# A change to a kernel

A Trainium2 kernel in raw Bass. Each change is traced through the code before it is run; then its result is given, and at the end why.

## The inputs

From the reference program:

~~~python
kernel_name = 'mk_seq_postln_d1_jaxref_r4_aea2b0'
~~~

The reference program's inputs, by name, type and shape:

~~~text
L0_attn_x: float32 [8, 512, 256]
L0_attn_w_down_q: float32 [128, 256]
L0_attn_w_down_kv: float32 [128, 256]
L0_attn_w_up_q: float32 [1024, 128]
L0_attn_w_up_k: float32 [1024, 128]
L0_attn_w_up_v: float32 [1024, 128]
L0_attn_w_out: float32 [256, 1024]
L0_attn_ln_scale: float32 [256]
L0_attn_ln_bias: float32 [256]
L0_ffn_w1_w: float32 [1024, 256]
L0_ffn_w1_s: float32 [1024]
L0_ffn_w2_w: float32 [1024, 256]
L0_ffn_w2_s: float32 [1024]
L0_ffn_h1_w: float32 [1024, 1024]
L0_ffn_h1_s: float32 [1024]
L0_ffn_h2_w: float32 [1024, 1024]
L0_ffn_h2_s: float32 [1024]
L0_ffn_w3_w: float32 [256, 1024]
L0_ffn_w3_s: float32 [256]
~~~

## The kernel

This version passes the check below. Parts that the changes do not touch are left out, as marked.

~~~python
from contextlib import ExitStack
import numpy as np
import concourse.bass as bass
from concourse import mybir
F32 = mybir.dt.float32
F32R = mybir.dt.float32r
I32 = mybir.dt.int32
ACT = mybir.ActivationFunctionType
ALU = mybir.AluOpType
AX = mybir.AxisListType
P = 128
NB, S, D = 8, 512, 256
H, DH = 16, 64
L = 128
F = 1024
TT = S // P
DT = D // P
FT = F // P
NG, GH = 4, 4
HP = H // 2
EPS = 1e-5
RSQRT_MAGIC = 1597463007.0
NEWTON = 3
LN_STEPS = 2 * TT + 2 + 4 * NEWTON + TT
PROLOGUE = ([("hT", 0), ("hT", 1), ("c", 0), ("c", 1)] + [("v", t, 0) for t in range(TT)]
            + [("qk", w, e, g) for g in range(2) for w in range(2) for e in range(2)])
PER_SEQ = {"hT": DT, "c": 2, "v": 2 * TT, "qk": 4 * NG, "rb": HP, "ot": DT, "ob": TT // 2}
def nth(b, key):
    what = key[0]
    at = {"v": lambda t, half: TT * half + t, "qk": lambda w, e, g: 4 * g + 2 * w + e}.get(what, lambda i: i)(*key[1:])
    return PER_SEQ[what] * b + (at + 1)
def qk(w, g):
    return [("qk", w, 0, g), ("qk", w, 1, g)]
SCHED = [
    ([], [("rb", 7)], [("oh", 0, 0), ("oh", 0, 1)]),
    ([("oh", 0, 2)], [("ot", 0)], [("oh", 1, 0), ("oh", 1, 1)]),
    ([("oh", 1, 2), ("ot", 1)], [("rb", 0)], []),
    ([], [("ob", 0)], [("ob", 1)]),
    (qk(0, 2), [("rb", 1)], []),
    (qk(1, 2), [("v", 0, 1)], [("v", 1, 1)]),
    ([("v", 2, 1)], [("rb", 2)], [("v", 3, 1)]),
    (qk(0, 3), [], []),
    (qk(1, 3), [("rb", 3)], [("hT", 0)]),
    ([("hT", 1)], [("c", 0)], [("c", 1)]),
    ([], [("rb", 4)], [("v", 0, 0)]),
    (qk(0, 0), [("v", 1, 0)], []),
    (qk(1, 0), [("rb", 5)], [("v", 2, 0)]),
    ([("v", 3, 0)], [], []),
    (qk(0, 1), [("rb", 6)], []),
    (qk(1, 1), [], []),
]
STEP = {
    "pe": "S0 T0 T1 m0 S1 V0 T2 m1 V1 T3 V2 m2 V3",
    "act": "C H0 H1 m0 E0 H2 m1 H3 E1 m2 R",
    "dve": "W X0 L0 l L1 I m0 l X1 L2 l m1 L3 l m2",
    "pool": "A R",
}
NPLACE = 3
OT = 4
LN_PIECE = 3
LN1_STEP, LN2_STEP = 5, 4
LN1_STEP, LN2_STEP = 1, 4
LN2_STORE, XR_LOAD = 7, 8
OF_PREV = [("rb", 7)] + [("oh", d, i) if i < 3 else ("ot", d) for d in range(2) for i in range(4)] + [("ob", 0), ("ob", 1)]
OF_NEXT = PROLOGUE
LAST_USE = [key for places in SCHED for place in places for key in place][-1]
SLOTS = 2 * GH
QK_READS = 4
WF_AT, WF_COLS = [], 0
for _cols in (DT * F, DT * F, FT * F, FT * F, FT * D):
    WF_AT.append((WF_COLS, _cols))
    WF_COLS += _cols
LO_MASK = 0xFFF
CHECKS = 8
CHUNK = WF_COLS // (NB * CHECKS)
NBK, NWH = 4, 4
BACK = TT // 2
def build(nc, x, w_dn, w_upq, w_upk, w_upv, w_o, ln_sb, rope, wf, s1, s2, sh1, sh2, s3, out):
    x1_dram = nc.dram_tensor("x1_dram", (NB, P, TT * D), F32, kind="Internal").ap()
    ident_sem = nc.alloc_semaphore("ident_built")
    with ExitStack() as keep:
        ident = keep.enter_context(nc.sbuf_tensor("ident", [P, P], F32))
        low_bits = keep.enter_context(nc.sbuf_tensor("low_bits", [P, CHUNK], I32))
        attention(nc, x, w_dn, w_upq, w_upk, w_upv, w_o, ln_sb, rope, x1_dram, ident, ident_sem, wf, low_bits)
        ffn(nc, x1_dram, wf, s1, s2, sh1, sh2, s3, out, ident, low_bits)
def layernorm(nc, dve, rows, dst, stats, mv, ve, y, t, chain, base):
    n = [0]
    wait_for = [0]
    def link(op, *args, last=False):
        if wait_for[0]:
            dve.wait_ge(chain, base + wait_for[0])
            wait_for[0] = 0
        op(*args).then_inc(chain, 1)
        n[0] += 1
        if last:
            wait_for[0] = n[0]
# ... lines 97 to 106 left out
    for _ in range(NEWTON):
# ... lines 108 to 114 left out
def all_of(steps):
    for _ in steps:
        pass
def attention(nc, x, w_dn, w_upq, w_upk, w_upv, w_o, ln_sb, rope, x1_dram, ident, ident_built, wf, low_bits):
    with ExitStack() as ctx:
        def sb(name, shape, dt=F32):
            return ctx.enter_context(nc.sbuf_tensor(name, shape, dt))
        def psum(name, shape):
            return ctx.enter_context(nc.psum_tensor(name, shape, F32))
        def sem(name):
            return ctx.enter_context(nc.semaphore(name))
        wdn = sb("wdn", [P, DT, 2 * L])
        wqk_hi = sb("wqk_hi", [P, 2, H * DH], F32R)
        wqk_lo = sb("wqk_lo", [P, 2, H * DH], F32R)
        wv_hi = sb("wv_hi", [P, H * DH], F32R)
        wv_lo = sb("wv_lo", [P, H * DH], F32R)
        wo = sb("wo", [P, HP, D])
        lnsb = sb("lnsb", [P, 2, DT])
        cs = sb("cs", [P, 2, S])
        xn = sb("xn", [P, TT, D])
        xr = sb("xr", [P, TT, D])
        c_hi = sb("c_hi", [P, 2, S], F32R)
        c_lo = sb("c_lo", [P, 2, S], F32R)
        rq = sb("rq", [P, 2, S])
        rm = sb("rm", [P, 3, S])
        hl = sb("hl", [P, 2, 2, S], F32R)
        q_st = sb("q_st", [P, SLOTS, S], F32R)
        k_st = sb("k_st", [P, SLOTS, 2, S], F32R)
        v_st = sb("v_st", [P, TT, H, 2 * DH], F32R)
        ex = sb("ex", [P, 2, TT, S])
        pt_hi = sb("pt_hi", [P, 2, S], F32R)
        pt_lo = sb("pt_lo", [P, 2, S], F32R)
        ua = sb("ua", [P, S])
        ub = sb("ub", [P, S])
        at = sb("at", [P, HP, S])
        negmax = sb("negmax", [P, 2, TT])
        rsum = sb("rsum", [P, H, TT])
        rinv = sb("rinv", [P, H, TT])
        rinv_b = sb("rinv_b", [P, TT, 2, DH])
        ln_t = [sb(f"ln_{n}", s) for n, s in (("st", [P, TT, 6]), ("mv", [P, TT, 2]), ("ve", [P, TT]),
                                              ("y", [P, TT]), ("t", [P, TT]))]
        hT = sb("hT", [P, DT, S])
        chunk = sb("chunk", [P, CHUNK], I32)
        raw = at
        ps_s = psum("ps_s", [P, TT, S])
        ps_t = psum("ps_t", [P, 2, S])
        ps_v = psum("ps_v", [P, S])
        ps_m = psum("ps_m", [P, S])
        w_loaded = sem("w_loaded")
        up_loaded = [sem(f"up{i}_loaded") for i in range(3)]
        w_hi_done = sem("w_hi_done")
        w_lo_done = sem("w_lo_done")
        xn_loaded = sem("xn_loaded")
        xr_loaded = sem("xr_loaded")
        ln1_chain = sem("ln1_chain")
        ln2_chain = sem("ln2_chain")
        x1_stored = sem("x1_stored")
        ready = {what: sem(f"{what}_ready") for what in PER_SEQ}
        done = {what: sem(f"{what}_done") for what in PER_SEQ}
        c_hi_done = sem("c_hi_done")
        v_hi_done = sem("v_hi_done")
        rope_mul = sem("rope_mul")
        rope_add = sem("rope_add")
        rope_hi = sem("rope_hi")
        rope_lo = sem("rope_lo")
        parked = sem("parked")
        placed = [[sem(f"placed_{n}{s}") for s in range(2)] for n in "qk"]
        s_ready = sem("s_ready")
        max_done = sem("max_done")
        exp_done = sem("exp_done")
        t_ready = sem("t_ready")
        pt_hi_done = sem("pt_hi_done")
        pt_lo_done = sem("pt_lo_done")
        pv_done = sem("pv_done")
        pv_copied = sem("pv_copied")
        u_summed = sem("u_summed")
        rinv_done = sem("rinv_done")
        rinv_b_done = sem("rinv_b_done")
        chunk_loaded = sem("chunk_loaded")
        chunk_seen = sem("chunk_seen")
        park = [[nc.dram_tensor(f"park_{n}{i}", (P, 4 * S), F32, kind="Internal").ap() for i in range(2)] for n in "qk"]
        x_v = x.rearrange("b (t p) d -> b p t d", p=P)
        wf_chunks = wf.rearrange("p (c n) -> c p n", n=CHUNK).bitcast(I32)
        x1_v = x1_dram.rearrange("b p (t d) -> b p t d", t=TT)
        def seqs(eng, body, prologue, epilogue):
            prologue()
            body(0, first=True)
            with eng.Fori(1, NB - 1) as b:
                body(b)
            body(NB - 1, last=True)
            epilogue()
        def keys(h, place, first, last):
            for key in SCHED[h][place]:
                of = -1 if key in OF_PREV else 1 if key in OF_NEXT else 0
                if not (first and of < 0) and not (last and of > 0):
                    yield key, of
        block = ctx.enter_context(nc.Block())
        @block.sync
        def _(sp):
            def moves(b, w, g):
                sp.wait_ge(rope_lo, 2 * NG * b + (2 * g + w + 1))
                spot = park[w][g % 2]
                sp.dma_start(spot, hl[:].rearrange("p e a s -> p (e a s)").bitcast(F32)).then_inc(parked, 16)
                sp.wait_ge(parked, 32 * NG * b + 16 * (2 * g + w + 1))
                s0 = GH * (g % 2)
                blocks = spot.rearrange("(j r) (e a s) -> a e r j s", j=GH, a=2, e=2)
                both = spot.rearrange("(j r) (e z) -> e r j z", j=GH, e=2)
                for half in range(2):
                    for e in range(2):
                        r0 = 64 * half + 32 * e
                        if w == 0:
                            sp.dma_start(q_st[r0:r0 + 32, s0:s0 + GH, :].bitcast(F32),
                                         blocks[half, e]).then_inc(placed[w][g % 2], 16)
                        else:
                            sp.dma_start(k_st[r0:r0 + 32, s0:s0 + GH].rearrange("r j a s -> r j (a s)").bitcast(F32),
                                         both[e]).then_inc(placed[w][g % 2], 16)
            def load_xn(b):
                sp.dma_start(xn[:], x_v[b]).then_inc(xn_loaded, 16)
            def load_xr(b):
                sp.dma_start(xr[:], x_v[b]).then_inc(xr_loaded, 16)
            def prologue():
                sp.dma_start(xn[:], x_v[0]).then_inc(xn_loaded, 16)
                sp.dma_start(lnsb[:], ln_sb).then_inc(w_loaded, 16)
                sp.dma_start(wdn[:], w_dn.rearrange("(k p) n -> p k n", p=P)).then_inc(w_loaded, 16)
                for i, w in enumerate((w_upq, w_upk, w_upv)):
                    sp.dma_start(raw[:, 2 * i:2 * i + 2, :], w.rearrange("p (a s) -> p a s", s=S)).then_inc(up_loaded[i], 16)
                sp.dma_start(cs[:], rope).then_inc(w_loaded, 16)
                sp.dma_start(wo[:], w_o.rearrange("(k p) n -> p k n", p=P)).then_inc(w_loaded, 16)
                load_xr(0)
                sp.wait_ge(done["hT"], DT)
                load_xn(1)
                for g in range(2):
                    for w in range(2):
                        moves(0, w, g)
            def store_x1(b):
                sp.wait_ge(ln2_chain, LN_STEPS * (b + 1))
                sp.dma_start(x1_v[b], xr[:]).then_inc(x1_stored, 16)
            def body(b, first=False, last=False):
                for h in range(H):
                    if h % (H // CHECKS) == 0:
                        i = h // (H // CHECKS)
                        sp.wait_ge(chunk_seen, CHECKS * b + (i + 1))
                        sp.dma_start(chunk[:], wf_chunks[CHECKS * b + i]).then_inc(chunk_loaded, 16)
                    if h == 0 and not last and not first:
                        sp.wait_ge(done["hT"], DT * b + DT)
                        load_xn(b + 1)
                    if h == LN2_STORE and not first:
                        store_x1(b - 1)
                    if h == XR_LOAD and not first:
                        sp.wait_ge(x1_stored, 16 * b)
                        load_xr(b)
                    for place in range(NPLACE):
                        for key, of in keys(h, place, first, last):
                            if key[0] == "qk" and key[2] == 1:
                                moves(b + of, key[1], key[3])
            def epilogue():
                store_x1(NB - 1)
                sp.wait_ge(x1_stored, 16 * NB)
            seqs(sp, body, prologue, epilogue)
        @block.tensor
        def _(pe):
            before = [None]
            def misc(b, key):
                what = key[0]
                if what in ("oh", "ot"):
                    d = key[1]
                    i = OT - 1 if what == "ot" else key[2]
                    if what == "oh" and i == 0:
                        pe.wait_ge(done[before[0][1][0]], nth(*before[0]))
                        pe.wait_ge(done["rb"], HP * b + HP)
                    for p in range(HP // OT * i, HP // OT * (i + 1)):
                        ins = nc.tensor.matmul(ps_m[:], wo[:, p, d * P:(d + 1) * P], at[:, p, :],
# ... lines 287 to 291 left out
                if before[0]:
                    pe.wait_ge(done[before[0][1][0]], nth(*before[0]))
                before[0] = (b, key)
                what = key[0]
# ... lines 296 to 299 left out
                elif what == "c":
                    pe.wait_ge(done["hT"], DT * b + DT)
                    for k in range(DT):
                        ins = nc.tensor.matmul(ps_m[:], wdn[:, k, key[1] * L:(key[1] + 1) * L], hT[:, k, :],
                                               start=k == 0, stop=k == DT - 1)
                elif what == "v":
                    pe.wait_ge(done["c"], 2 * b + 2)
                    t, half = key[1], key[2]
                    lhs = (c_hi, c_hi, c_lo)
# ... lines 309 to 312 left out
                elif what == "qk":
                    pe.wait_ge(done["c"], 2 * b + 2)
                    w, e, g = key[1:]
                    col = (2 * g + e) * P
# ... lines 317 to 327 left out
                elif what == "ob":
                    pe.wait_ge(done["ot"], DT * b + DT)
                    for i in range(2):
                        t = 2 * key[1] + i
# ... lines 332 to 335 left out
            def scores(b, h, pair):
                slot, g = h % SLOTS, h // GH
                if pair == 0 and h % GH == 0:
                    for w in range(2):
                        pe.wait_ge(placed[w][g % 2], 16 * QK_READS * (NG // 2 * b + (g // 2 + 1)))
                if h > 0:
                    pe.wait_ge(exp_done, TT * H * b + TT * (h - 1) + 2 * pair + 2)
# ... lines 343 to 350 left out
            def transposes(b, h, kt):
                n = TT * h + kt
                if kt == 0:
                    pe.wait_ge(exp_done, TT * H * b + TT * (h + 1))
                if n >= 2:
                    pe.wait_ge(pt_lo_done, TT * H * b + n - 1)
                for t in range(TT):
                    ins = nc.tensor.transpose(ps_t[:, kt % 2, t * P:(t + 1) * P], ex[:, h % 2, t, kt * P:(kt + 1) * P], ident[:])
                ins.then_inc(t_ready, 1)
            def values(b, h, kt):
                if kt == 0:
                    pe.wait_ge(pv_copied, H * b + h)
                    if h == 0:
                        pe.wait_ge(done["v"], 2 * TT * b + TT)
                    if h == H // 2:
                        pe.wait_ge(done["v"], 2 * TT * b + 2 * TT)
                pe.wait_ge(pt_lo_done, TT * H * b + TT * h + kt + 1)
                nc.tensor.matmul(ps_v[:], v_st[:, kt, h, :], pt_hi[:, kt % 2, :], start=kt == 0, stop=False)
                nc.tensor.matmul(ps_v[:], v_st[:, kt, h, :], pt_lo[:, kt % 2, :], start=False,
                                 stop=kt == TT - 1).then_inc(pv_done, 1)
            def prologue():
                pe.wait_ge(ident_built, 2)
                pe.wait_ge(w_loaded, 64)
                pe.wait_ge(w_lo_done, 3)
                for key in PROLOGUE:
                    misc(0, key)
                scores(0, 0, 0)
                scores(0, 0, 1)
            def body(b, first=False, last=False):
                if not first:
                    before[0] = (b, LAST_USE)
                def place(h, i):
                    for key, of in keys(h, i, first, last):
                        misc(b + of, key)
                def next_scores(h, pair):
                    if h + 1 < H:
                        scores(b, h + 1, pair)
                    elif not last:
                        scores(b + 1, 0, pair)
                for h in range(H):
                    for tok in STEP["pe"].split():
                        i = int(tok[1])
                        {"S": lambda: next_scores(h, i), "T": lambda: transposes(b, h, i), "m": lambda: place(h, i),
                         "V": lambda: values(b, h, i)}[tok[0]]()
            def epilogue():
                for key in OF_PREV:
                    misc(NB - 1, key)
            seqs(pe, body, prologue, epilogue)
        @block.scalar
        def _(act):
            def exps(b, h, pair):
                act.wait_ge(max_done, 2 * H * b + (2 * h + pair + 1))
                for t in (2 * pair, 2 * pair + 1):
                    nc.scalar.activation(ex[:, h % 2, t, :], ps_s[:, t, :], ACT.Exp, bias=negmax[:, h % 2, t:t + 1],
                                         accum_out=rsum[:, h, t:t + 1]).then_inc(exp_done, 1)
            def pt_his(b, h, kt):
                n = TT * h + kt
                act.wait_ge(t_ready, TT * H * b + (n + 1))
                if n >= 2:
                    act.wait_ge(pv_done, TT * H * b + (n - 1))
                nc.scalar.activation(pt_hi[:, kt % 2, :], ps_t[:, kt % 2, :], ACT.Copy).then_inc(pt_hi_done, 1)
            def copy_pv(b, h):
                act.wait_ge(pv_done, TT * H * b + (TT * h + TT))
                act.wait_ge(done["rb"], HP * b + h // 2)
                r = DH * (h % 2)
                nc.scalar.activation(ua[r:r + DH, :], ps_v[0:DH, :], ACT.Copy)
                nc.scalar.activation(ub[r:r + DH, :], ps_v[DH:2 * DH, :], ACT.Copy).then_inc(pv_copied, 1)
            def rope_his(b, w, g):
                act.wait_ge(rope_add, 2 * NG * b + (2 * g + w + 1))
                act.wait_ge(parked, 32 * NG * b + 16 * (2 * g + w))
                nc.scalar.activation(hl[:, :, 0, :], rm[:, 0:2, :], ACT.Copy).then_inc(rope_hi, 1)
            def misc(b, key):
                what = key[0]
                if what in ("c", "v", "ot", "qk"):
                    act.wait_ge(ready[what], nth(b, key))
                if what == "c":
                    nc.scalar.activation(c_hi[:, key[1], :], ps_m[:], ACT.Copy).then_inc(c_hi_done, 1)
                elif what == "v":
                    t, half = key[1:]
                    nc.scalar.activation(v_st[:, t, half * (H // 2):(half + 1) * (H // 2), 0:DH],
                                         ps_m[:].rearrange("p (h d) -> p h d", d=DH), ACT.Copy).then_inc(v_hi_done, 1)
                elif what == "qk":
                    w, e, g = key[1:]
                    if e == 0:
                        act.wait_ge(rope_add, 2 * NG * b + (2 * g + w))
                    nc.scalar.activation(rq[:, e, :], ps_m[:], ACT.Copy).then_inc(done["qk"], 1)
                elif what == "ot":
                    nc.scalar.activation(hT[:, key[1], :], ps_m[:], ACT.Copy).then_inc(done["ot"], 1)
            def prologue():
                for key in PROLOGUE:
                    misc(0, key)
                    if key[0] == "qk" and key[2] == 1:
                        rope_his(0, key[1], key[3])
                exps(0, 0, 0)
                exps(0, 0, 1)
            def body(b, first=False, last=False):
                def place(h, i):
                    for key, of in keys(h, i, first, last):
                        misc(b + of, key)
                def next_exps(h, pair):
                    if h + 1 < H:
                        exps(b, h + 1, pair)
                    elif not last:
                        exps(b + 1, 0, pair)
                def rope(h):
                    for i in range(NPLACE):
                        for key, of in keys(h, i, first, last):
                            if key[0] == "qk" and key[2] == 1:
                                rope_his(b + of, key[1], key[3])
                def copy_prev(h):
                    if h > 0:
                        copy_pv(b, h - 1)
                    elif not first:
                        copy_pv(b - 1, H - 1)
                for h in range(H):
                    for tok in STEP["act"].split():
                        i = int((tok + "0")[1])
                        {"C": lambda: copy_prev(h), "H": lambda: pt_his(b, h, i), "m": lambda: place(h, i),
                         "E": lambda: next_exps(h, i), "R": lambda: rope(h)}[tok[0]]()
            def epilogue():
                copy_pv(NB - 1, H - 1)
                for key in OF_PREV:
                    misc(NB - 1, key)
            seqs(act, body, prologue, epilogue)
        @block.vector
        def _(dve):
            def maxes(b, h, pair):
                dve.wait_ge(s_ready, 2 * H * b + (2 * h + pair + 1))
                nc.vector.tensor_reduce(negmax[:, h % 2, 2 * pair:2 * pair + 2], ps_s[:, 2 * pair:2 * pair + 2, :],
                                        AX.X, ALU.max, negate=True).then_inc(max_done, 1)
            def pt_los(b, h, kt):
                dve.wait_ge(pt_hi_done, TT * H * b + (TT * h + kt + 1))
                nc.vector.tensor_tensor(pt_lo[:, kt % 2, :], ps_t[:, kt % 2, :], pt_hi[:, kt % 2, :].bitcast(F32),
                                        ALU.subtract).then_inc(pt_lo_done, 1)
            def rinvs(b, p):
                dve.wait_ge(exp_done, TT * H * b + TT * 2 * (p + 1))
                r = rinv[:, 2 * p:2 * p + 2, :]
                nc.vector.reciprocal(r, rsum[:, 2 * p:2 * p + 2, :]).then_inc(rinv_done, 1)
                dve.wait_ge(rinv_done, HP * b + (p + 1))
                nc.vector.tensor_copy(rinv_b[:], r.rearrange("p h t -> p t h").unsqueeze(3).broadcast_to([P, TT, 2, DH])
                                      ).then_inc(rinv_b_done, 1)
            def misc(b, key):
# ... lines 493 to 495 left out
                if what == "hT":
                    d = key[1]
                    nc.vector.tensor_scalar(hT[:, d, :], ps_m[:], lnsb[:, 0, d:d + 1], lnsb[:, 1, d:d + 1],
                                            ALU.mult, ALU.add).then_inc(done["hT"], 1)
                elif what == "c":
                    dve.wait_ge(c_hi_done, 2 * b + (key[1] + 1))
                    nc.vector.tensor_tensor(c_lo[:, key[1], :], ps_m[:], c_hi[:, key[1], :].bitcast(F32),
                                            ALU.subtract).then_inc(done["c"], 1)
                elif what == "v":
                    t, half = key[1:]
                    dve.wait_ge(v_hi_done, nth(b, key))
                    heads = slice_of(half)
                    nc.vector.tensor_tensor(v_st[:, t, heads[0]:heads[1], DH:2 * DH],
                                            ps_m[:].rearrange("p (h d) -> p h d", d=DH),
                                            v_st[:, t, heads[0]:heads[1], 0:DH].bitcast(F32),
                                            ALU.subtract).then_inc(done["v"], 1)
                elif what == "rb":
                    p = key[1]
                    dve.wait_ge(u_summed, HP * b + (p + 1))
                    nc.vector.tensor_tensor(at[:, p, :], ps_m[:], ua[:], ALU.mult).then_inc(done["rb"], 1)
                elif what == "ob":
                    u = key[1]
                    dve.wait_ge(xr_loaded, 16 * b + 16)
                    v = xr[:, 2 * u:2 * u + 2, :].rearrange("p t d -> p (t d)")
                    nc.vector.scalar_tensor_tensor(out=v, in0=v, scalar=2.0, in1=ps_m[:], op0=ALU.mult,
                                                   op1=ALU.add).then_inc(done["ob"], 1)
            def ln1(b):
                dve.wait_ge(xn_loaded, 16 * b + 16)
                return layernorm(nc, dve, xn, xn, *ln_t, ln1_chain, LN_STEPS * b)
            def ln2(b):
                dve.wait_ge(done["ob"], 2 * b + 2)
                return layernorm(nc, dve, xr, xr, *ln_t, ln2_chain, LN_STEPS * b)
            def prologue():
                for i, (hi, lo, scale) in enumerate(((wqk_hi[:, 0], wqk_lo[:, 0], DH ** -0.5),
                                                     (wqk_hi[:, 1], wqk_lo[:, 1], 1.0), (wv_hi[:], wv_lo[:], 1.0))):
                    dve.wait_ge(up_loaded[i], 16)
                    r = raw[:, 2 * i:2 * i + 2, :].rearrange("p a s -> p (a s)")
                    nc.vector.tensor_scalar(hi, r, scale, None, ALU.mult).then_inc(w_hi_done, 1)
                    dve.wait_ge(w_hi_done, i + 1)
                    nc.vector.scalar_tensor_tensor(out=lo, in0=r, scalar=scale, in1=hi.bitcast(F32), op0=ALU.mult,
                                                   op1=ALU.subtract).then_inc(w_lo_done, 1)
                all_of(ln1(0))
                dve.wait_ge(w_loaded, 64)
                for key in PROLOGUE:
                    misc(0, key)
                maxes(0, 0, 0)
                maxes(0, 0, 1)
            def body(b, first=False, last=False):
                def place(h, i):
                    for key, of in keys(h, i, first, last):
                        misc(b + of, key)
                def next_maxes(h, pair):
                    if h + 1 < H:
                        maxes(b, h + 1, pair)
                    elif not last:
                        maxes(b + 1, 0, pair)
                def gather(h):
                    if h % (H // CHECKS) == (H // CHECKS) - 1:
                        n = h // (H // CHECKS)
                        dve.wait_ge(chunk_loaded, 16 * CHECKS * b + 16 * (n + 1))
                        dve.wait_ge(chunk_seen, CHECKS * b + (n + 1))
                        nc.vector.tensor_tensor(low_bits[:], low_bits[:], chunk[:], ALU.bitwise_or).then_inc(chunk_seen, 1)
                norms = [None]
                def piece(h):
                    if norms[0] is None:
                        return
                    for _ in range(LN_PIECE):
                        if next(norms[0], "end") == "end":
                            norms[0] = None
                            return
                for h in range(H):
                    if h == LN2_STEP and not first:
                        if norms[0]:
                            all_of(norms[0])
                        norms[0] = ln2(b - 1)
                    if h == LN1_STEP and not last:
                        if norms[0]:
                            all_of(norms[0])
                        norms[0] = ln1(b + 1)
                    for tok in STEP["dve"].split():
                        i = int((tok + "0")[1])
                        {"W": lambda: gather(h), "X": lambda: next_maxes(h, i), "L": lambda: pt_los(b, h, i),
                         "l": lambda: piece(h), "m": lambda: place(h, i),
                         "I": lambda: rinvs(b, h // 2) if h % 2 == 1 else None}[tok[0]]()
                if norms[0]:
                    all_of(norms[0])
            def epilogue():
                for key in OF_PREV:
                    misc(NB - 1, key)
                all_of(ln2(NB - 1))
            seqs(dve, body, prologue, epilogue)
        @block.gpsimd
        def _(pool):
            def add_parts(b, p):
                pool.wait_ge(pv_copied, H * b + (2 * p + 2))
                nc.gpsimd.tensor_tensor(ua[:], ua[:], ub[:], ALU.add).then_inc(u_summed, 1)
            def rotate(b, w, g):
                pool.wait_ge(done["qk"], nth(b, ("qk", w, 1, g)))
                if not isinstance(b, int) or b + w + g > 0:
                    pool.wait_ge(rope_lo, 2 * NG * b + (2 * g + w))
                cos, sin = cs[:, 0, :], cs[:, 1, :]
                nc.gpsimd.tensor_tensor(rm[:, 0, :], rq[:, 0, :], cos, ALU.mult)
                nc.gpsimd.tensor_tensor(rm[:, 1, :], rq[:, 0, :], sin, ALU.mult).then_inc(rope_mul, 1)
                nc.gpsimd.tensor_tensor(rm[:, 2, :], rq[:, 1, :], sin, ALU.mult)
                pool.wait_ge(rope_mul, 4 * NG * b + 2 * (2 * g + w) + 1)
                nc.gpsimd.tensor_tensor(rq[:, 0, :], rq[:, 1, :], cos, ALU.mult).then_inc(rope_mul, 1)
                pool.wait_ge(rope_mul, 4 * NG * b + 2 * (2 * g + w + 1))
                nc.gpsimd.tensor_tensor(rm[:, 0, :], rm[:, 0, :], rm[:, 2, :], ALU.subtract)
                nc.gpsimd.tensor_tensor(rm[:, 1, :], rm[:, 1, :], rq[:, 0, :], ALU.add).then_inc(rope_add, 1)
                pool.wait_ge(rope_hi, 2 * NG * b + (2 * g + w + 1))
                nc.gpsimd.tensor_tensor(hl[:, :, 1, :], rm[:, 0:2, :], hl[:, :, 0, :].bitcast(F32),
                                        ALU.subtract).then_inc(rope_lo, 1)
            def prologue():
                nc.gpsimd.memset(ident[:], 0.0).then_inc(ident_built, 1)
                pool.wait_ge(ident_built, 1)
                nc.gpsimd.affine_select(out=ident[:], in_=ident[:], compare_op=ALU.not_equal, fill=1.0, base=0,
                                        pattern=[[-1, P]], channel_multiplier=1).then_inc(ident_built, 1)
                nc.gpsimd.memset(low_bits[:], 0).then_inc(chunk_seen, 1)
                pool.wait_ge(w_loaded, 64)
                for g in range(2):
                    for w in range(2):
                        rotate(0, w, g)
            def body(b, first=False, last=False):
                for h in range(H):
                    if h % 2 == 0 and h > 0:
                        add_parts(b, h // 2 - 1)
                    elif h == 0 and not first:
                        add_parts(b - 1, HP - 1)
                    for i in range(NPLACE):
                        for key, of in keys(h, i, first, last):
                            if key[0] == "qk" and key[2] == 1:
                                rotate(b + of, key[1], key[3])
            def epilogue():
                add_parts(NB - 1, HP - 1)
            seqs(pool, body, prologue, epilogue)
def slice_of(half):
    return half * (H // 2), (half + 1) * (H // 2)
def ffn(nc, x1_dram, wf, s1, s2, sh1, sh2, s3, out, ident, low_bits):
    with ExitStack() as ctx:
        def sb(name, shape, dt=F32):
            return ctx.enter_context(nc.sbuf_tensor(name, shape, dt))
        def sem(name):
            return ctx.enter_context(nc.semaphore(name))
        with nc.sbuf_tensor("w_f32", [P, WF_COLS], F32) as w_f32:
            pass
        w_r = sb("w_r", [P, WF_COLS], F32R)
        sc = sb("sc", [P, 4, FT])
        s3_sb = sb("s3_sb", [P, DT])
# ... lines 644 to 654 left out
        bank = ctx.enter_context(nc.psum_tensor("bank", [P, NBK, S], F32))
        bank_y = ctx.enter_context(nc.psum_tensor("bank_y", [P, DT, S], F32))
        bank_x = ctx.enter_context(nc.psum_tensor("bank_x", [P, 2, S], F32))
# ... lines 658 to 682 left out
        def seqs(eng, seq):
            seq(0, 0, 1, first=True)
            with eng.Fori(0, NB // 2 - 1) as i:
                seq(2 * i + 1, 1, i + 2)
                seq(2 * i + 2, 0, i + 2)
            seq(NB - 1, 1, None, last=True)
        @block.sync
        def _(sp):
# ... lines 691 to 694 left out
            for i, (at, cols) in enumerate(WF_AT):
                sp.dma_start(w_f32[:, at:at + cols], wf[:, at:at + cols]).then_inc(w_loaded[i], 16)
            sp.dma_start(xf[1][:], x1_v[1]).then_inc(xf_loaded[1], 16)
            def store(b, u):
                sp.wait_ge(ln_chain, LN_STEPS * b + LN_STEPS)
                sp.dma_start(out_v[b], xf[u][:]).then_inc(stored, 16)
            def seq(b, u, load, first=False, last=False):
                if not first:
                    store(b - 1, 1 - u)
                    if not last:
                        sp.wait_ge(stored, 16 * b)
                        sp.dma_start(xf[1 - u][:], x1_v[b + 1]).then_inc(xf_loaded[1 - u], 16)
            seqs(sp, seq)
            store(NB - 1, 1)
            sp.wait_ge(stored, 16 * NB)
        @block.tensor
        def _(pe):
            def x_in(u, load):
                pe.wait_ge(xf_loaded[u], 16 * load)
                for d in range(DT):
                    for t in range(TT):
                        ins = nc.tensor.transpose(bank_x[:, d, t * P:(t + 1) * P], xf[u][:, t, d * P:(d + 1) * P],
                                                  ident[:])
                    ins.then_inc(x_turned, 1)
            def back(b):
                for v in range(BACK):
                    for t in (2 * v, 2 * v + 1):
                        for d in range(DT):
                            if t == 0:
                                pe.wait_ge(y_copied, DT * b + d + 1)
                            ins = nc.tensor.transpose(bank_x[:, v, (t % 2) * D + d * P:(t % 2) * D + (d + 1) * P],
                                                      yT[:, d, t * P:(t + 1) * P], ident[:])
                    ins.then_inc(y_turned, 1)
            def network(dt):
                def weights(i, m, k, width):
                    at = WF_AT[i][0] + k * width + m * P
                    return (w_r if dt == F32R else w_f32)[:, at:at + P]
                def product(dst, w, x, k, k_tiles):
                    for part in range(2):
                        xp = x[:, k, part, :] if dt == F32R else x[:, k, part, :].bitcast(F32)
                        ins = nc.tensor.matmul(dst, w, xp, start=k + part == 0, stop=k + part == k_tiles)
                    return ins
                def begin(b, n, first):
                    m = n - NBK
                    if m < 0:
                        if not first:
                            pe.wait_ge(gelu_done, 2 * FT * b + (m + 1))
                    elif m < 2 * FT:
                        pe.wait_ge((gate_done, gated)[m % 2], FT * b + (m // 2 + 1))
                    else:
                        pe.wait_ge(gelu_done, 2 * FT * b + (m - 2 * FT + 1))
                    return bank[:, n % NBK, :]
                def seq(b, u, load, first=False, last=False):
                    for m in range(FT):
                        for j in range(2):
# ... lines 750 to 752 left out
                            for k in range(DT):
                                if m == 0 and j == 0:
                                    pe.wait_ge(xT_lo, DT * b + (k + 1))
                                ins = product(dst, weights(j, m, k, F), xT, k, DT)
                            ins.then_inc(filled, 1)
# ... lines 758 to 795 left out
        @block.gpsimd
        def _(pool):
            pool.wait_ge(flag_steps, 4)
            flag = pool.value_load(general[0:1, 0:1], min_val=0, max_val=1)
            with pool.If(flag > 0):
                for i in range(len(WF_AT)):
                    pool.wait_ge(w_rounded[i], 1)
                pool.dma_start(w_f32[:], wf).then_inc(w_again, 16)
        @block.scalar
        def _(act):
            def x_parts(b):
                for d in range(DT):
                    act.wait_ge(x_turned, DT * b + (d + 1))
                    nc.scalar.activation(xT[:, d, 0, :], bank_x[:, d, :], ACT.Copy).then_inc(xT_hi, 1)
            def hi(b, n, dst):
                nc.scalar.activation(dst[:, n % FT, 0, :], whole[:, n % NWH, :], ACT.Copy).then_inc(hi_done, 1)
            def seq(b, u, load, first=False, last=False):
                for m in range(FT + 1):
                    if m < FT:
                        act.wait_ge(filled, 4 * FT * b + (2 * m + 1))
                        if m >= 2:
                            act.wait_ge(gated, FT * b + (m - 1))
                        nc.scalar.activation(gate[:, m % 2, :], bank[:, 2 * m % NBK, :], ACT.Silu,
                                             scale=sc[:, 0, m:m + 1]).then_inc(gate_done, 1)
                    if m > 0:
                        act.wait_ge(gated, FT * b + m)
                        hi(b, m - 1, act_a)
                for j, dst in enumerate((act_b, act_a)):
                    for m in range(FT):
                        n = FT + FT * j + m
                        act.wait_ge(filled, 4 * FT * b + (FT + n + 1))
                        act.wait_ge(lo_done, 3 * FT * b + (n - NWH + 1))
                        nc.scalar.activation(whole[:, n % NWH, :], bank[:, (FT + n) % NBK, :], ACT.Gelu,
                                             scale=sc[:, 2 + j, m:m + 1]).then_inc(gelu_done, 1)
                        act.wait_ge(gelu_done, 2 * FT * b + (n - FT + 1))
                        hi(b, n, dst)
                if not last:
                    x_parts(b + 1)
                for d in range(DT):
                    act.wait_ge(y_ready, DT * b + (d + 1))
                    nc.scalar.activation(yT[:, d, :], bank_y[:, d, :], ACT.Copy,
                                         scale=s3_sb[:, d:d + 1]).then_inc(y_copied, 1)
            act.wait_ge(sc_loaded, 80)
            x_parts(0)
            for i in (2, 4):
                act.wait_ge(w_loaded[i], 16)
                at, cols = WF_AT[i]
                nc.scalar.activation(w_r[:, at:at + cols], w_f32[:, at:at + cols], ACT.Copy).then_inc(w_rounded[i], 1)
            seqs(act, seq)
        @block.vector
        def _(dve):
            def x_parts(b):
                for d in range(DT):
                    dve.wait_ge(xT_hi, DT * b + (d + 1))
                    nc.vector.tensor_tensor(xT[:, d, 1, :], bank_x[:, d, :], xT[:, d, 0, :].bitcast(F32),
                                            ALU.subtract).then_inc(xT_lo, 1)
            def lo(b, n, dst):
                dve.wait_ge(hi_done, 3 * FT * b + (n + 1))
                nc.vector.tensor_tensor(dst[:, n % FT, 1, :], whole[:, n % NWH, :], dst[:, n % FT, 0, :].bitcast(F32),
                                        ALU.subtract).then_inc(lo_done, 1)
            def finish(b, u):
                for v in range(BACK):
                    dve.wait_ge(y_turned, BACK * b + (v + 1))
                    rows = xf[u][:, 2 * v:2 * v + 2, :].rearrange("p t d -> p (t d)")
                    nc.vector.tensor_tensor(rows, rows, bank_x[:, v, :], ALU.add).then_inc(y_added, 1)
                dve.wait_ge(y_added, BACK * b + BACK)
                all_of(layernorm(nc, dve, xf[u], xf[u], *ln_t, ln_chain, LN_STEPS * b))
            def seq(b, u, load, first=False, last=False):
                for m in range(FT + 1):
                    if m < FT:
                        dve.wait_ge(filled, 4 * FT * b + (2 * m + 2))
                        dve.wait_ge(gate_done, FT * b + (m + 1))
                        nc.vector.scalar_tensor_tensor(out=whole[:, m % NWH, :], in0=bank[:, (2 * m + 1) % NBK, :],
                                                       scalar=sc[:, 1, m:m + 1], in1=gate[:, m % 2, :], op0=ALU.mult,
                                                       op1=ALU.mult).then_inc(gated, 1)
                    if m > 0:
                        lo(b, m - 1, act_a)
# ... lines 873 to 876 left out
                if not last:
                    x_parts(b + 1)
            nc.vector.tensor_scalar(low_bits[:], low_bits[:], LO_MASK, None, ALU.bitwise_and).then_inc(flag_steps, 1)
            dve.wait_ge(flag_steps, 1)
            nc.vector.tensor_reduce(low[:], low_bits[:], AX.X, ALU.max).then_inc(flag_steps, 1)
            dve.wait_ge(flag_across, 1)
            nc.vector.tensor_reduce(low[0:1, :], bank_x[0:1, 0, 0:P], AX.X, ALU.max).then_inc(flag_steps, 1)
            dve.wait_ge(flag_steps, 3)
            nc.vector.tensor_scalar(general[:], low[0:1, :], 1.0, None, ALU.min).then_inc(flag_steps, 1)
            dve.wait_ge(sc_loaded, 80)
            x_parts(0)
            for i in (0, 1, 3):
                dve.wait_ge(w_loaded[i], 16)
                at, cols = WF_AT[i]
                nc.vector.tensor_copy(w_r[:, at:at + cols], w_f32[:, at:at + cols]).then_inc(w_rounded[i], 1)
            seqs(dve, seq)
            finish(NB - 1, 1)
def kernel(**inputs):
# ... lines 895 to 898 left out
    A, B = "L0_attn_", "L0_ffn_"
    def even_odd(w):
        return w.reshape(NG, GH, DH // 2, 2, L).transpose(4, 0, 3, 1, 2).reshape(L, H * DH)
# ... lines 902 to 904 left out
    rope = np.stack([np.tile(fn(twice).T, (GH, 1)) for fn in (np.cos, np.sin)], 1).astype(f32)
    def per_partition(v):
        return v.reshape(-1, P).T
    def k_tiles(w):
        return w.reshape(w.shape[0], -1, P).transpose(2, 1, 0).reshape(P, -1)
# ... lines 910 to 916 left out
        "wf": np.concatenate([k_tiles(got[B + n + "_w"]) for n in ("w1", "w2", "h1", "h2", "w3")], 1),
# ... lines 918 to 923 left out
    args = [nc.dram_tensor(k, v.shape, mybir.dt.from_np(v.dtype), kind="ExternalInput").ap() for k, v in arrays.items()]
    out = nc.dram_tensor("out", (NB, S, D), F32, kind="ExternalOutput").ap()
# ... lines 926 to 928 left out
~~~

## The check

Each version is built for the chip and then run in the instruction-level simulator with its race detector on. The run must end, and the outputs must be finite and agree with the reference within bounds. A version can fail by a data race, a semaphore race, a deadlock, NaN or inf, wrong values, a read of memory that it has not written, or a refusal by the build. The simulator fills memory that was never written with NaN and refuses most reads of bytes that still belong to an earlier tile.

## Change 1, to the kernel above

~~~diff
--- before.py
+++ after.py
@@ -23,7 +23,7 @@
 NEWTON = 3
 LN_STEPS = 2 * TT + 2 + 4 * NEWTON + TT
 PROLOGUE = ([("hT", 0), ("hT", 1), ("c", 0), ("c", 1)] + [("v", t, 0) for t in range(TT)]
-            + [("qk", w, e, g) for g in range(2) for w in range(2) for e in range(2)])
+            + [("qk", w, e, g) for g in range(2) for w in range(2) for e in range(2) if (w, g) != (1, 1)])
 PER_SEQ = {"hT": DT, "c": 2, "v": 2 * TT, "qk": 4 * NG, "rb": HP, "ot": DT, "ob": TT // 2}
 def nth(b, key):
     what = key[0]
@@ -32,26 +32,26 @@
 def qk(w, g):
     return [("qk", w, 0, g), ("qk", w, 1, g)]
 SCHED = [
-    ([], [("rb", 7)], [("oh", 0, 0), ("oh", 0, 1)]),
+    (qk(1, 1), [("rb", 7)], [("oh", 0, 0), ("oh", 0, 1)]),
     ([("oh", 0, 2)], [("ot", 0)], [("oh", 1, 0), ("oh", 1, 1)]),
-    ([("oh", 1, 2), ("ot", 1)], [("rb", 0)], []),
-    ([], [("ob", 0)], [("ob", 1)]),
-    (qk(0, 2), [("rb", 1)], []),
-    (qk(1, 2), [("v", 0, 1)], [("v", 1, 1)]),
-    ([("v", 2, 1)], [("rb", 2)], [("v", 3, 1)]),
-    (qk(0, 3), [], []),
-    (qk(1, 3), [("rb", 3)], [("hT", 0)]),
-    ([("hT", 1)], [("c", 0)], [("c", 1)]),
-    ([], [("rb", 4)], [("v", 0, 0)]),
-    (qk(0, 0), [("v", 1, 0)], []),
-    (qk(1, 0), [("rb", 5)], [("v", 2, 0)]),
-    ([("v", 3, 0)], [], []),
+    ([("oh", 1, 2), ("ot", 1)], [("rb", 0)], qk(0, 2)),
+    ([("ob", 0)], [("ob", 1)], []),
+    (qk(1, 2), [("rb", 1)], []),
+    ([("v", 0, 1)], [("v", 1, 1)], [("v", 2, 1)]),
+    (qk(0, 3), [("rb", 2)], [("v", 3, 1)]),
+    ([], [("hT", 0)], [("hT", 1)]),
+    (qk(1, 3), [("rb", 3)], []),
+    ([], [("c", 0)], [("c", 1)]),
+    (qk(0, 0), [("rb", 4)], []),
+    ([("v", 0, 0)], [("v", 1, 0)], []),
+    (qk(1, 0), [("rb", 5)], []),
+    ([("v", 2, 0)], [("v", 3, 0)], []),
     (qk(0, 1), [("rb", 6)], []),
-    (qk(1, 1), [], []),
+    ([], [], []),
 ]
 STEP = {
     "pe": "S0 T0 T1 m0 S1 V0 T2 m1 V1 T3 V2 m2 V3",
-    "act": "C H0 H1 m0 E0 H2 m1 H3 E1 m2 R",
+    "act": "C H0 H1 m0 E0 H2 m1 R H3 E1 m2",
     "dve": "W X0 L0 l L1 I m0 l X1 L2 l m1 L3 l m2",
     "pool": "A R",
 }
@@ -71,7 +71,7 @@
     WF_AT.append((WF_COLS, _cols))
     WF_COLS += _cols
 LO_MASK = 0xFFF
-CHECKS = 8
+CHECKS = 16
 CHUNK = WF_COLS // (NB * CHECKS)
 NBK, NWH = 4, 4
 BACK = TT // 2
@@ -136,7 +136,7 @@
         c_hi = sb("c_hi", [P, 2, S], F32R)
         c_lo = sb("c_lo", [P, 2, S], F32R)
         rq = sb("rq", [P, 2, S])
-        rm = sb("rm", [P, 3, S])
+        rm = sb("rm", [P, 4, S])
         hl = sb("hl", [P, 2, 2, S], F32R)
         q_st = sb("q_st", [P, SLOTS, S], F32R)
         k_st = sb("k_st", [P, SLOTS, 2, S], F32R)
@@ -243,9 +243,8 @@
                 load_xr(0)
                 sp.wait_ge(done["hT"], DT)
                 load_xn(1)
-                for g in range(2):
-                    for w in range(2):
-                        moves(0, w, g)
+                for w, g in ((0, 0), (1, 0), (0, 1)):
+                    moves(0, w, g)
             def store_x1(b):
                 sp.wait_ge(ln2_chain, LN_STEPS * (b + 1))
                 sp.dma_start(x1_v[b], xr[:]).then_inc(x1_stored, 16)
@@ -432,7 +431,7 @@
                 elif what == "qk":
                     w, e, g = key[1:]
                     if e == 0:
-                        act.wait_ge(rope_add, 2 * NG * b + (2 * g + w))
+                        act.wait_ge(rope_mul, 4 * NG * b + 2 * (2 * g + w))
                     nc.scalar.activation(rq[:, e, :], ps_m[:], ACT.Copy).then_inc(done["qk"], 1)
                 elif what == "ot":
                     nc.scalar.activation(hT[:, key[1], :], ps_m[:], ACT.Copy).then_inc(done["ot"], 1)
@@ -453,8 +452,10 @@
                     elif not last:
                         exps(b + 1, 0, pair)
                 def rope(h):
+                    if h == 0:
+                        return
                     for i in range(NPLACE):
-                        for key, of in keys(h, i, first, last):
+                        for key, of in keys(h - 1, i, first, last):
                             if key[0] == "qk" and key[2] == 1:
                                 rope_his(b + of, key[1], key[3])
                 def copy_prev(h):
@@ -597,11 +598,11 @@
                 nc.gpsimd.tensor_tensor(rm[:, 0, :], rq[:, 0, :], cos, ALU.mult)
                 nc.gpsimd.tensor_tensor(rm[:, 1, :], rq[:, 0, :], sin, ALU.mult).then_inc(rope_mul, 1)
                 nc.gpsimd.tensor_tensor(rm[:, 2, :], rq[:, 1, :], sin, ALU.mult)
-                pool.wait_ge(rope_mul, 4 * NG * b + 2 * (2 * g + w) + 1)
-                nc.gpsimd.tensor_tensor(rq[:, 0, :], rq[:, 1, :], cos, ALU.mult).then_inc(rope_mul, 1)
+                nc.gpsimd.tensor_tensor(rm[:, 3, :], rq[:, 1, :], cos, ALU.mult).then_inc(rope_mul, 1)
                 pool.wait_ge(rope_mul, 4 * NG * b + 2 * (2 * g + w + 1))
                 nc.gpsimd.tensor_tensor(rm[:, 0, :], rm[:, 0, :], rm[:, 2, :], ALU.subtract)
-                nc.gpsimd.tensor_tensor(rm[:, 1, :], rm[:, 1, :], rq[:, 0, :], ALU.add).then_inc(rope_add, 1)
+                nc.gpsimd.tensor_tensor(rm[:, 1, :], rm[:, 1, :], rm[:, 3, :], ALU.add).then_inc(rope_add, 1)
+            def rope_los(b, w, g):
                 pool.wait_ge(rope_hi, 2 * NG * b + (2 * g + w + 1))
                 nc.gpsimd.tensor_tensor(hl[:, :, 1, :], rm[:, 0:2, :], hl[:, :, 0, :].bitcast(F32),
                                         ALU.subtract).then_inc(rope_lo, 1)
@@ -612,9 +613,9 @@
                                         pattern=[[-1, P]], channel_multiplier=1).then_inc(ident_built, 1)
                 nc.gpsimd.memset(low_bits[:], 0).then_inc(chunk_seen, 1)
                 pool.wait_ge(w_loaded, 64)
-                for g in range(2):
-                    for w in range(2):
-                        rotate(0, w, g)
+                for w, g in ((0, 0), (1, 0), (0, 1)):
+                    rotate(0, w, g)
+                    rope_los(0, w, g)
             def body(b, first=False, last=False):
                 for h in range(H):
                     if h % 2 == 0 and h > 0:
@@ -625,6 +626,10 @@
                         for key, of in keys(h, i, first, last):
                             if key[0] == "qk" and key[2] == 1:
                                 rotate(b + of, key[1], key[3])
+                    for i in range(NPLACE if h else 0):
+                        for key, of in keys(h - 1, i, first, last):
+                            if key[0] == "qk" and key[2] == 1:
+                                rope_los(b + of, key[1], key[3])
             def epilogue():
                 add_parts(NB - 1, HP - 1)
             seqs(pool, body, prologue, epilogue)
~~~

### Trace

**Step 1. The hunks in order.**
- `PROLOGUE` drops `("qk",1,0,1)` and `("qk",1,1,1)`. `OF_NEXT` is this list.
- `SCHED` gains `qk(1,1)` at head 0, place 0. It moves the other keys and leaves row 15 empty. `LAST_USE` is computed from it.
- `STEP["act"]` moves `R` ahead of `H3 E1 m2`, still behind `E0`.
- `CHECKS` goes from 8 to 16. This alters `CHUNK`, `chunk`, `low_bits`, `chunk_seen` and `chunk_loaded`.
- `rm` grows to four rows.
- The sync prologue issues three `moves` in place of four.
- The ACT write of `rq` waits on `rope_mul` in place of `rope_add`.
- ACT `rope(h)` now serves the keys of head h-1 and nothing at head 0.
- `rotate` writes `rm[:, 3, :]` in place of `rq[:, 0, :]`. `rope_los` is split off and runs one head later.

**Step 2. Does the space still fit?**
- `WF_COLS` = 2048+2048+8192+8192+2048 = 22528, so `CHUNK` = 22528/128 = 176 columns, exact. `chunk` and `low_bits` take 704 bytes each.
- Running sum per partition: ident, low_bits, wdn 3264; the up weights and wo give 36032; lnsb, cs, xn, xr 48336; c_hi, c_lo, rq 60624; rm 8192 and hl 8192 give 77008; q_st 93392; k_st 126160; v_st 158928; ex 175312; pt_hi and pt_lo 183504; ua and ub 187600; at 203984; negmax, rsum, rinv 204528; rinv_b 206576; ln tiles 206752; hT 210848; chunk 211552.
- The Trainium skill's SBUF page gives about 208 KiB usable, which is 212992. About 1.4 KiB remains, so the space closes.

**Step 3. Do the qk counts stay in order?**
- `nth` for qk is 16b + 4g+2w+e+1. The emission order is (0,0),(1,0),(0,1) in the prologue, then (1,1) at head 0, (0,2) at 2, (1,2) at 4, (0,3) at 6, (1,3) at 8.
- The next sequence follows with (0,0) at 10, (1,0) at 12 and (0,1) at 14. The order is monotone.
- `qk(1,1)` is in neither `OF_PREV` nor `OF_NEXT`, so of = 0 and it belongs to the current sequence. `rope_lo` for it in sequence 0 must reach 2*1+1+1 = 4.

**Step 4. Is `rq` overwritten too early?** ACT at e == 0 waits for `rope_mul` at 16b+2(2g+w). That is both increments of every earlier rotation, and the second sits on the multiply into `rm[:, 3, :]`, issued after the other reads of `rq`. The final add no longer reads `rq`. The add and subtract wait for the full count of this rotation. `rm` itself is protected by `pool.wait_ge(rope_lo, ...)` at the top of `rotate`. The new operand is SBUF F32 on Pool, which is legal.

**Step 5. Chunk counts with CHECKS = 16.** `h % 1 == 0` holds at every head, so sync loads chunk h at head h after `chunk_seen` reaches 16b+h+1. DVE gathers at every head with `n = h`, waiting for `chunk_loaded` at 256b+16(h+1). The memset supplies the first `chunk_seen`. The counts agree. Formerly the load was at even heads and the gather at odd heads, which left a head of slack. That slack is gone, so a question follows: can sync always reach the load of chunk h before DVE needs it?

**Step 6. Sync at head 0 of body 0.** It loads chunk 0, so `chunk_loaded` reaches 16. Then `keys(0, 0, first=True, ...)` yields `("qk",1,1,1)`, and `moves(0,1,1)` begins with `sp.wait_ge(rope_lo, 4)`. Chunk 1 is loaded only at head 1, behind this wait in the same instruction stream.

**Step 7. Who supplies the fourth `rope_lo`?** The prologue gives three. At head 0 Pool runs `rotate(0,1,1)`; its `range(NPLACE if h else 0)` is empty there. At head 1 it runs `rope_los(0,1,1)`, which waits `rope_hi` ≥ 4. The prologue of ACT gives three `rope_hi`, since its list also lacks the key. The fourth comes from `rope(1)`, because `rope(0)` returns at once.

**Step 8. ACT's path to `rope(1)`.** Head 1 runs `C H0 H1 m0 E0 H2 m1 R`. `E0` is `exps(0,2,0)`, which waits `max_done` ≥ 2*2+0+1 = 5. `R` stands behind it.

**Step 9. Who supplies the fifth `max_done`?** The DVE prologue gives 2 and head 0 gives `maxes(0,1,0)` and `maxes(0,1,1)`, total 4. The fifth is `X0` of head 1. DVE's string is `W X0 ...`, so `gather(1)` comes first, with `dve.wait_ge(chunk_loaded, 32)`. Only 16 have arrived, and the other 16 come from chunk 1 in step 6.

The ring is closed: sync waits for `rope_lo` 4, Pool for `rope_hi` 4, ACT for `max_done` 5, DVE for `chunk_loaded` 32, and sync holds the load. No wait in it depends on timing or on an omitted line. The same ring would not close in the earlier version, where `gather(1)` used chunk 0.

**Step 10. The PE bank chain and `LAST_USE`.** The flattened `SCHED` now ends with row 14's `("rb", 6)`, since row 15 is empty. At the start of a later body, `before[0] = (b, LAST_USE)`. Formerly that key was `qk(1,1)`, of = 1, already issued for sequence b. Now `rb 6` has of = 0, so the previous body did it for b-1.

At b = 1 the first `misc` waits `done["rb"]` ≥ 8*1+7 = 15, while only 7 have been counted. The remaining ones need PE work behind this wait. That is a second stop of the same kind, met later. In body 0 the chain keeps the prologue's last key, `("qk",0,1,1)`, and is sound.

**Step 11. Remaining places before the first stop.** In the prologue the three `moves`, `rotate` and `rope_los` pair up with three qk couples. `hl` is rewritten by `rope_his` only after `parked` counts the earlier move. `rope_hi` 4 is never reached. Scores of head 1 use group 0, already placed. No unordered access was found in this stretch among the printed lines.

**Step 12. Weighing.** Two faults were found, both waits that can never be met. The ring at head 1 of body 0 comes first and holds on every schedule; the `LAST_USE` wait in body 1 would stop the run even without it. The forecast is that the kernel builds, starts, and then hangs.

Verdict before the run: it deadlocks (chance of passing: 2 in 100).

### Result

The version deadlocked.

~~~text
DeadlockException: Deadlock detected!
simulate(): machine quiescent with 46 timeline(s) still parked — deadlock:
  core 0 I-3634: parked on SemWait { wait: SyncWait { sync_type: semaphore, id: 138, ant_name: Some("max_done"), wait_mode: sem_ge_imm, wait_value: Some(5), wait_reg: None }, receive_overhead_ns: 8 }
  core 0 I-5289: parked on SemWait { wait: SyncWait { sync_type: semaphore, id: 148, ant_name: Some("chunk_loaded"), wait_mode: sem_ge_imm, wait_value: Some(32), wait_reg: None }, receive_overhead_ns: 11 }
  core 0 I-667: parked on SemWait { wait: SyncWait { sync_type: semaphore, id: 142, ant_name: Some("pt_lo_done"), wait_mode: sem_ge_imm, wait_value: Some(5), wait_reg: None }, receive_overhead_ns: 29 }
[cut]
~~~

## Trying a fix

Steps 5 to 9 name this ring: `max_done` 5 is ACT's wait and `chunk_loaded` 32 is `gather(1)` ahead of `X0`. Moving `W` behind `m2` lets DVE feed ACT's `R` first. Step 10's `LAST_USE` belongs to `b - 1`. The message is cut.

~~~diff
--- before.py
+++ after.py
@@ -53,5 +53,5 @@
     "pe": "S0 T0 T1 m0 S1 V0 T2 m1 V1 T3 V2 m2 V3",
     "act": "C H0 H1 m0 E0 H2 m1 R H3 E1 m2",
-    "dve": "W X0 L0 l L1 I m0 l X1 L2 l m1 L3 l m2",
+    "dve": "X0 L0 l L1 I m0 l X1 L2 l m1 L3 l m2 W",
     "pool": "A R",
 }
@@ -378,5 +378,5 @@
             def body(b, first=False, last=False):
                 if not first:
-                    before[0] = (b, LAST_USE)
+                    before[0] = (b - 1, LAST_USE)
                 def place(h, i):
                     for key, of in keys(h, i, first, last):
~~~

At odd heads ACT's `R`, Pool's `rope_los` and the sync `moves` now need only DVE work ahead of `W`, so the chunk load is reached. The bank wait becomes 8(b-1)+7, the count already made by `rb 6`. Chunk counts and the space total stay. The new risk is a race or wait in the rearranged `SCHED` that the hang hid, perhaps through a left-out line. The printed counts and buffer reuses agree, so a pass is likely. Chance of passing: 85 in 100.

The patched version passed the check.

The run confirms that both hunks together let every sequence finish with accepted outputs; neither hunk was tested alone, and the patched version was not run on a chip. The patch cures the fault and keeps the change, `CHECKS = 16` included. It gives up a gather early in the head: chunk h+1 can be loaded only once the DVE stream of head h has reached its end. No further printed place needs mending.

## Why change 1 failed

The rule comes from the code: no engine passes an unmet wait in its own stream. In the earlier kernel `moves(0, 1, 1)` stood in the sync prologue, ahead of every chunk load, and the `rope_lo` it waited for came from the prologues of ACT and Pool. `gather(1)` then used chunk 0, whose load had no such `moves` between it and the start of body 0. The second rule is that a wait on the last bank use must name the sequence for which PE last issued that use. Formerly the last key ran ahead for `b`. A chip would hang too: the missing increments exist on no timing.

The trace in hindsight. Step 9 decided it, closing the ring from steps 6 to 8. Its `rope_lo` 4 and `rope_hi` 4 are not in the printed part of the message, though the code gives them.

Step 10's second fault holds by the code but was not run by itself, since the patched version mends it in the same patch. There `(b - 1, LAST_USE)` makes the wait at the start of body 1 one for `done["rb"]` 7, which body 0 has supplied. The pass also bears out the counts of steps 3 and 5, and the result of the change had already settled that the build accepts the space summed in step 2.

To carry over. When a change removes the slack between a load and its use and also moves other waits onto the loading queue, follow each wait ahead of the load through every engine back to the consumer. When a schedule table is reordered, recompute any key taken from its last entry, with its sequence offset.
